# Transformer block with memory attention and routed mixture-of-experts feed-forward

A Trainium2 kernel in raw Bass, and a series of changes to it. Each change is traced through the code, then its result is given.

The kernel embeds 32 images of 37 tokens in 11 tiles of 111 tokens, runs causal attention with a per-head memory term, and applies a shared feed-forward part and a two-expert routed one. Many matrix products use fp16 high and low parts, and `PRODUCTS` lists the three kept pairs for each of two contraction blocks. The feed-forward part runs as 10 shared units followed by 26 slot units: the tensor engine fills up-projection banks, the scalar engine applies Silu, and the scalar and vector engines split the hidden values into `hid_hi` and `hid_lo`. The tensor engine then forms the down product, the vector engine scales it into `y`, and the gpsimd queue adds the slot rows to `out`. Every engine has its own program, and only counting semaphores such as `hid_ready`, `hid_acted`, `hi_ready`, `lo_ready` and `y_ready` order them.

## The inputs

The reference program's inputs, by name, type and shape:

~~~text
x: float32 [32, 3, 96, 96]
cls_tok: float32 [1, 1, 256]
L0_tok_W: float32 [256, 768]
L0_tok_b: float32 [256]
L0_attn_Wq: float32 [256, 256]
L0_attn_Wk: float32 [256, 256]
L0_attn_Wv: float32 [256, 256]
L0_attn_Wo: float32 [256, 256]
L0_attn_bo: float32 [256]
L0_attn_betas: float32 [1, 4, 1, 1]
L0_attn_mem: float32 [4, 64, 64]
L0_attn_z: float32 [4, 64, 1]
L0_ffn_shared_w1: float32 [1024, 256]
L0_ffn_shared_w2: float32 [256, 1024]
L0_ffn_experts_w1: float32 [8, 1024, 256]
L0_ffn_experts_w2: float32 [8, 256, 1024]
L0_ffn_gate_w: float32 [8, 256]
~~~

## The kernel

This version passes the check below. Parts that the changes do not touch are left out, as marked.

~~~python
from contextlib import ExitStack
import concourse.bass as bass
from concourse import mybir
ALU = mybir.AluOpType
ACT = mybir.ActivationFunctionType
F32 = mybir.dt.float32
F16 = mybir.dt.float16
U32 = mybir.dt.uint32
I32 = mybir.dt.int32
AX_X = mybir.AxisListType.X
P = 128
IMAGES, SEQ, D = 32, 37, 256
PER_TILE = 3
T = PER_TILE * SEQ
NT = -(-IMAGES // PER_TILE)
TOKENS = IMAGES * SEQ
LAST = TOKENS - (NT - 1) * T
HEADS, HD = 4, 64
KC = D // P
PATCH = 768
PC = PATCH // P
EXPERTS, HIDDEN = 8, 1024
HC = HIDDEN // P
SLOT_TILES = (2 * TOKENS + EXPERTS * (P - 1)) // P
EPS = 1e-5
ROUND = 1.5 * 2.0 ** 23
X_SCALE, W_SCALE, H_SCALE, G_SCALE = 64.0, 64.0, 16.0, 2.0 ** 14
CHUNK = 1024
CHUNKS = 4
UP_CHUNKS = 2
ACT_HI = 8
EW = CHUNKS * 2 * CHUNK
STAGES = 6
EARLY = 4
EMBED_PARTS = 3
WARM = 37
RING = 7
PATCH_RING = 3
ROWS = 4
POOL_ROWS = 5
DVE_XLN = (0, 1, 2, NT - 2)
PRODUCTS = ((0, 0, 0), (0, 0, 1), (0, 1, 0), (0, 1, 1), (1, 0, 0), (1, 0, 1))
UNITS = 10
UNIT = -(-TOKENS // UNITS)
def build(nc, patches, w_embed, embed_bias, w_qk, w_v, w_o, out_bias, betas, mem_z, w_ffn, w_gate,
          ident, ident16, causal, before, valid, token_id, dummy_id, lower, iota, steps, out):
    x_rows = nc.dram_tensor("x_rows", [NT * T, 2 * D], F16, kind="Internal").ap()
    with ExitStack() as ctx:
        def sb(name, shape, dt=F32):
            return ctx.enter_context(nc.sbuf_tensor(name, shape, dt))
        def sem(name):
            return ctx.enter_context(nc.semaphore(name))
        bank = [ctx.enter_context(nc.psum_tensor(f"bank{i}", [P, 512], F32)) for i in range(8)]
# ... lines 54 to 102 left out
        PATCH_CHUNK = EARLY * CHUNKS + used[0] // CHUNK
# ... lines 104 to 231 left out
        w_hi = sem("w_hi")
        w_lo = sem("w_lo")
        slot_rows_in = [sem(f"slot_rows_in{i}") for i in range(4)]
        x_turned = sem("x_turned")
        x_t_ready = sem("x_t_ready")
        hid_ready = sem("hid_ready")
        hid_acted = sem("hid_acted")
        hi_ready = sem("hi_ready")
        lo_ready = sem("lo_ready")
        last_up = sem("last_up")
        last_acted = sem("last_acted")
        last_hi = sem("last_hi")
        last_lo = sem("last_lo")
        y_ready = sem("y_ready")
        y_half = sem("y_half")
        y_scaled = sem("y_scaled")
        shared_out = [sem(f"shared_out{i}") for i in range(3)]
        added = sem("added")
        def staged(eng, c):
            eng.wait_ge(stage_in[c % STAGES], 16 * (c // STAGES + 1))
        NCHUNK = (EXPERTS + 1) * CHUNKS
        STEPS = NT + 5
        STEP_CHUNKS = [0, 0, 0, 1, 1, 1, 1, 1, 1, 1, 1, 1]
        STEP_CHUNKS += [0] * (STEPS - len(STEP_CHUNKS))
        FRONT_CHUNKS = sum(STEP_CHUNKS)
        DRAIN_CHUNKS = 4
# ... lines 258 to 263 left out
        LATE_SHARED = [0, 0, 0, 0, 1, 1, 1, 2, 2, 2]
        LATE_SLOT = [2, 2, 2, 2, 2, 2, 2]
        LATE_COUNTS = LATE_SHARED + LATE_SLOT
# ... lines 267 to 272 left out
        def wait_split(eng, chunks):
            eng.wait_ge(w_lo, chunks)
# ... lines 275 to 277 left out
        def hi_of(c):
            return pair_of(c, 0)
        def lo_of(c):
            return pair_of(c, 1)
        def staged_of(c):
            return stage[:, c % STAGES].rearrange("p (g d) -> p g d", d=D)
        def w_rows(c):
            return w_ffn[c // CHUNKS, :, CHUNK * (c % CHUNKS):CHUNK * (c % CHUNKS + 1)]
# ... lines 286 to 289 left out
        def y_place(j):
            return 2 if j == SLOT_TILES - 1 else j % 2
        block = ctx.enter_context(nc.Block())
        def rows_bank(t):
            return bank[3] if t < NT - 3 else bank[0]
        def logits_in(t):
            at = bank[1] if t <= NT - 7 else bank[6]
            return at[0:T, D:D + 2 * EXPERTS]
        def up_bank(n, half_):
            return 1 + 4 * half_ if n < UNITS else 2 * (n % 2) + half_
        def down_bank(n):
# ... lines 301 to 303 left out
        def tokens_of(n):
            return min(UNIT, TOKENS - n * UNIT)
        def last_tile(n):
            return (n * UNIT + tokens_of(n) - 1) // T
        @block.sync
        def _(sp):
# ... lines 310 to 322 left out
            for part_ in range(EMBED_PARTS):
                each = PC // EMBED_PARTS
                sp.dma_start(s_we[:, part_ * each:(part_ + 1) * each].rearrange("p a b -> p (a b)"),
                             w_embed[:, part_ * each * D:(part_ + 1) * each * D]
                             ).then_inc(embed_in[part_], 16)
            sp.dma_start(s_eb[0:T], embed_bias).then_inc(bias_in, 16)
            load_patches(1)
            sp.dma_start(id16[:], ident16).then_inc(ident_in, 16)
            load_patches(2)
            sp.dma_start(stage[:, 4], w_qk).then_inc(w_qk_in, 16)
            sp.dma_start(stage[:, 5, 0:KC * D], w_v).then_inc(w_v_in, 16)
            sp.dma_start(s_ob[0:T], out_bias).then_inc(out_bias_in, 16)
            load_patches(3)
            for dst, src in ((s_causal[0:T], causal), (s_id, ident), (s_beta, betas),
                             (s_mem_z.rearrange("p a b -> p (a b)"), mem_z),
                             (s_wo.rearrange("p a b -> p (a b)"), w_o),
                             (s_wg.rearrange("p a b -> p (a b)"), w_gate)):
                sp.dma_start(dst, src).then_inc(attn_in, 16)
            load_patches(4)
            for dst, src in ((s_before[0:T], before), (s_valid[0:T], valid), (s_tid[0:T], token_id),
                             (s_dummy[:], dummy_id), (s_lower[0:T], lower), (s_iota[:], iota),
                             (s_steps[0:T], steps)):
                sp.dma_start(dst, src).then_inc(route_in, 16)
            sp.wait_ge(dummy_zero, 1)
            sp.dma_start(out[TOKENS:TOKENS + P], y[:, 2]).then_inc(dummy_out, 16)
# ... lines 348 to 365 left out
        def _(pe):
# ... lines 367 to 383 left out
            def turn_prob(t):
                pe.wait_ge(prob_ready, t + 1)
                if t >= 1:
                    pe.wait_ge(prob_t_ready, t)
                for hd in range(HEADS):
                    mm = nc.tensor.transpose(bank[2][0:T, hd * T:(hd + 1) * T],
                                             prob[0:T, t % 2, hd * T:(hd + 1) * T], s_id[0:T, 0:T])
                mm.then_inc(prob_turned, 1)
            def turn_attn(t):
                pe.wait_ge(attn_ready, t + 1)
                if t >= 1:
                    pe.wait_ge(attn_t_ready, t)
                if t >= 2:
                    pe.wait_ge(x2_t_ready, min(t - 1, NT - 3))
                for k in range(KC):
                    mm = nc.tensor.transpose(bank[3][:, k * T:(k + 1) * T],
                                             attn[0:T, t % 2, k * P:(k + 1) * P], s_id[0:T, 0:T])
                mm.then_inc(attn_turned, 1)
            def turn_xln(t):
                pe.wait_ge(xln_lo_ready, t + 1)
                if t == 0:
                    pe.wait_ge(ident_in, 16)
                    pe.wait_ge(h_ready, 2)
                if t >= 1:
                    pe.wait_ge(xln_t_ready, t)
                if t >= 6:
                    pe.wait_ge(top_done, t - 5)
                for q in range(4):
                    mm = nc.tensor.transpose(bank[1][:].bitcast(F16)[:, q * 128:q * 128 + T],
                                             xln_pair[0:T, t % 2, q * P:(q + 1) * P], id16[0:T, 0:T])
                mm.then_inc(xln_turned, 1)
            def embed(t):
# ... lines 416 to 425 left out
                mm.then_inc(embed_ready, 1)
            def turn_rows(t):
                pe.wait_ge(row_lo_ready, t + 1)
                if t < NT - 3:
                    pe.wait_ge(attn_t_ready, t + 2)
                else:
                    pe.wait_ge(attn_ready, NT)
                if t >= 1:
                    pe.wait_ge(x2_t_ready, t)
                for q in range(4):
                    mm = nc.tensor.transpose(rows_bank(t)[:].bitcast(F16)[:, q * 128:q * 128 + T],
                                             rows[0:T, t % ROWS, q * P:(q + 1) * P], id16[0:T, 0:T])
                mm.then_inc(x2_turned, 1)
            def project_qk(t):
                pe.wait_ge(xln_t_ready, t + 1)
                if t == 0:
                    pe.wait_ge(proj_lo, 1)
                if t >= 1:
                    pe.wait_ge(qk_copied, t)
                for o in range(4):
                    for n, (w, x, k) in enumerate(PRODUCTS):
                        mm = nc.tensor.matmul(bank[5][:, o * T:(o + 1) * T],
                                              w_qk16[:, k, w, o * P:(o + 1) * P],
                                              xln_t[:, t % 2, 2 * x + k], start=(n == 0), stop=(n == 5))
                mm.then_inc(qk_ready, 1)
            def project_v(t):
                if t == 0:
                    pe.wait_ge(proj_lo, 2)
                if t >= 1:
                    pe.wait_ge(v_copied, t)
                if t == NT - 1:
                    pe.wait_ge(top_done, t - 4)
                for n, (x, w, k) in enumerate(PRODUCTS):
                    mm = nc.tensor.matmul(bank[6][0:T, 0:D], xln_t[:, t % 2, 2 * x + k], w_v16[:, k, w],
                                          start=(n == 0), stop=(n == 5))
                mm.then_inc(v_ready, 1)
# ... lines 462 to 477 left out
            def project_out(t):
                pe.wait_ge(attn_t_ready, t + 1)
                pe.wait_ge(h_ready, min(t + 7, NT))
                if t >= 1:
                    pe.wait_ge(h2_ready, t)
                for k in range(KC):
                    mm = nc.tensor.matmul(bank[4][0:T, D:2 * D], attn_t[:, t % 2, k], s_wo[:, k],
                                          start=(k == 0), stop=(k == KC - 1))
                mm.then_inc(wo_ready, 1)
            def logits(t):
                pe.wait_ge(x2_t_ready, t + 1)
                if t == 0:
                    pe.wait_ge(gate_pair_ready, 1)
                if t <= NT - 7:
                    pe.wait_ge(xln_t_ready, t + 6)
                else:
                    pe.wait_ge(v_copied, min(t + 5, NT))
                if t >= 1:
                    pe.wait_ge(top_done, t)
                both = logits_in(t)
                for k in range(KC):
                    nc.tensor.matmul(both, x2_t[:, k, t * T:(t + 1) * T],
                                     gate_pair[:, k].rearrange("p a b -> p (a b)"),
                                     start=(k == 0), stop=False)
                    mm = nc.tensor.matmul(both[:, 0:EXPERTS], x2_t[:, 2 + k, t * T:(t + 1) * T],
                                          gate_pair[:, k, 0], start=False, stop=(k == KC - 1))
                mm.then_inc(logits_ready, 1)
            def turn(src):
                for q in range(4):
                    mm = nc.tensor.transpose(bank[4][:].bitcast(F16)[:, q * P:(q + 1) * P],
                                             src[:, q * P:(q + 1) * P], id16[:])
                mm.then_inc(x_turned, 1)
            def up_half(n, half_, m, base, x_of):
# ... lines 511 to 519 left out
                mm.then_inc(hid_ready, 1)
            def shared_up(n, half_):
                m = tokens_of(n)
                if n == 0:
                    wait_split(pe, CHUNKS)
                    if half_ == 0:
                        pe.wait_ge(xln_t_ready, NT)
                    else:
                        pe.wait_ge(qk_copied, NT)
                else:
                    pe.wait_ge(hid_acted, 2 * (n - 1) + half_ + 1)
                pe.wait_ge(x2_t_ready, last_tile(n) + 1)
                up_half(n, half_, m, 0, lambda q: x2_t[:, q, n * UNIT:n * UNIT + m])
            def shared_down(n, half_):
                pe.wait_ge(lo_ready, 2 * n + half_ + 1)
                if half_ == 0:
                    if n == 0:
                        pe.wait_ge(prob_t_ready, NT)
                    elif n < 5:
                        pe.wait_ge(y_scaled, n)
                    elif n == 5:
                        pe.wait_ge(top_done, NT)
                        pe.wait_ge(v_copied, NT)
                    else:
                        pe.wait_ge(y_scaled, n - 1)
                for c in range(4 * half_, 4 * half_ + 4):
                    shared_chunk(n, c)
# ... lines 547 to 576 left out
                embed(s + 2)
                if 0 <= s - 3:
                    mix_values(s - 3)
                if s == 0 or s >= 3:
                    turn_xln(s)
                if 0 <= s - 5:
                    turn_rows(s - 5)
                if 0 <= s - 4:
                    project_out(s - 4)
            s = NT - 2
            turn_prob(s - 3)
            logits(s - 6)
            project_qk(s - 1)
            turn_attn(s - 4)
            scores(s - 2)
            project_v(s - 1)
            project_out(s - 4)
            turn_xln(s)
            mix_values(s - 3)
            def ranks():
                pe.wait_ge(members_ready, 1)
                pe.wait_ge(attn_ready, NT)
                pe.wait_ge(route_in, 7 * 16)
                pe.wait_ge(ones_ready, 1)
                flat = bank[7][0:T, 0:(NT + 1) * 8]
                nc.tensor.matmul(flat, s_before[0:T, :], member[0:T].rearrange("p a b -> p (a b)"),
                                 start=True, stop=False)
                for t in range(NT):
                    later = flat[:, (t + 1) * 8:].rearrange("p (a b) -> p a b", b=8)
                    src = member[0:T, t:t + 1, :].broadcast_to([T, NT - t, 8])
                    mm = nc.tensor.matmul(later, ones[0:T, :], src, start=False, stop=(t == NT - 1))
                mm.then_inc(ranks_ready, 1)
            def inverse():
                pe.wait_ge(tables_ready, 1)
                pe.wait_ge(tile_values_ready, 1)
                for a in range(2 * NT):
                    mm = nc.tensor.matmul(bank[7][:, 0:5 * SLOT_TILES], in_row[0:T, a],
                                          in_tile[0:T, a].rearrange("p c b -> p (c b)"),
                                          start=(a == 0), stop=(a == 2 * NT - 1))
                mm.then_inc(inverse_ready, 1)
            def narrow_chunk(n, b, base, c):
                if n == UNITS + SLOT_TILES - 1 and c >= 4:
                    if c % 2 == 0:
                        pe.wait_ge(last_lo, c // 2 - 1)
                elif c % 4 == 0:
                    pe.wait_ge(lo_ready, 2 * n + c // 4 + 1)
                at = base + 2 * KC * CHUNK + c * 2 * D
                for hid, w in ((hid_hi, 0), (hid_hi, 1), (hid_lo, 0)):
                    mm = nc.tensor.matmul(bank[5 + b][:, 0:D], hid[:, b, c * P:(c + 1) * P],
                                          weights[:, bass.ds(at + w * D, D)],
                                          start=(c == 0 and hid is hid_hi and w == 0),
                                          stop=(c == HC - 1 and hid is hid_lo))
                if c == HC - 1:
                    mm.then_inc(y_ready, 1)
            turn_prob(NT - 4)
            turn_rows(NT - 7)
            project_qk(NT - 2)
            logits(NT - 7)
            turn_attn(NT - 5)
            scores(NT - 3)
            project_v(NT - 2)
            project_out(NT - 5)
            turn_xln(NT - 1)
            mix_values(NT - 4)
            turn_rows(NT - 6)
            turn_prob(NT - 3)
            logits(NT - 6)
# ... lines 644 to 669 left out
            project_out(NT - 1)
            turn_rows(NT - 3)
            shared_up(2, 0)
            logits(NT - 3)
            shared_up(2, 1)
            shared_down(1, 0)
            turn_rows(NT - 2)
            shared_down(1, 1)
            logits(NT - 2)
            turn_rows(NT - 1)
            shared_up(3, 0)
            logits(NT - 1)
            shared_up(3, 1)
            for n in range(4, UNITS):
                shared_down(n - 2, 0)
                shared_down(n - 2, 1)
                if n == 8:
                    inverse()
                shared_up(n, 0)
                if n == 4:
                    ranks()
                shared_up(n, 1)
            base_of = {}
            def know(j):
                base_of[j] = nc.values_load_multi_w_load_instructions(
                    expert_of[0:1, j:j + 1], engines=[mybir.EngineType.PE], min_val=EW, max_val=EXPERTS * EW,
                    skip_runtime_bounds_check_because="an expert's number is clamped to 1..EXPERTS where "
                                                      "expert_of is written")[1][0]
            def rows_of(j):
                pe.wait_ge(slot_rows_in[j % 4], 16 * (j // 4 + 1))
                if j == 0:
                    pe.wait_ge(h2_ready, NT)
                turn(slot_rows[:, j % 4])
            shared_down(UNITS - 2, 0)
            rows_of(0)
            shared_down(UNITS - 2, 1)
            pe.wait_ge(experts_known, 1)
            know(0)
            know(1)
            def up_chunk(n, b, m, base, c):
                to = bank[4] if n == UNITS + SLOT_TILES - 1 and c >= 6 else bank[2 * b + c // 4]
                o = to[:, c % 4 * P:c % 4 * P + m]
                col = c * P
                for k in range(KC):
                    for w, x in ((0, 0), (0, 1), (1, 0)):
                        mm = nc.tensor.matmul(
                            o, weights[:, bass.ds(base + 2 * k * CHUNK + 2 * (col - col % D)
                                                  + w * D + col % D, P)],
                            x_t[:, b, (2 * x + k) * P:(2 * x + k) * P + m],
                            start=(k == 0 and w + x == 0), stop=(k == 1 and w == 1))
                if n == UNITS + SLOT_TILES - 1 and c >= 4:
                    if c % 2 == 1:
                        mm.then_inc(last_up, 1)
                elif c % 4 == 3:
                    mm.then_inc(hid_ready, 1)
            def down_chunk(n, b, m, base, c):
                if c % 4 == 0:
                    pe.wait_ge(lo_ready, 2 * n + c // 4 + 1)
                at = base + 2 * KC * CHUNK + c * 2 * D
                nc.tensor.matmul(bank[5 + b][0:m, :], hid_hi[:, b, c * P:c * P + m],
                                 weights[:, bass.ds(at, 2 * D)], start=(c == 0), stop=False)
                mm = nc.tensor.matmul(bank[5 + b][0:m, 0:D], hid_lo[:, b, c * P:c * P + m],
                                      weights[:, bass.ds(at, D)], start=False, stop=(c == HC - 1))
                if c == HC - 1:
                    mm.then_inc(y_ready, 1)
            def first_slot():
                wait_split(pe, CHUNKS + UP_CHUNKS)
                n = UNITS
                pe.wait_ge(x_t_ready, 1)
                for c in range(HC):
                    up_chunk(n, 0, P, base_of[0], c)
                    if c == 5:
                        rows_of(1)
                    if c % 4 == 0:
                        pe.wait_ge(lo_ready, 2 * (UNITS - 1) + c // 4 + 1)
                    if c == 0:
                        pe.wait_ge(y_scaled, UNITS - 2)
                    shared_chunk(UNITS - 1, c)
                pe.wait_ge(y_scaled, UNITS - 1)
            def slot_step(j):
                this_expert, last_expert = base_of[j], base_of[j - 1]
                if j < EXPERTS:
                    wait_split(pe, (j + 1) * CHUNKS + UP_CHUNKS)
                n, b = UNITS + j, j % 2
                pe.wait_ge(x_t_ready, j + 1)
                for c in range(HC):
                    up_chunk(n, b, P, this_expert, c)
                    if c == 4 and j + 1 < SLOT_TILES:
                        rows_of(j + 1)
                        know(j + 1)
                    if c == 0 and j <= EXPERTS:
                        wait_split(pe, (j + 1) * CHUNKS)
                    down_chunk(n - 1, 1 - b, P, last_expert, c)
            def late_slot(j):
                this_expert, last_expert = base_of[j], base_of[j - 1]
                n, b = UNITS + j, j % 2
                pe.wait_ge(x_t_ready, j + 1)
                for c in range(HC):
                    up_chunk(n, b, P, this_expert, c)
                    if 1 <= c <= HC // 2:
                        narrow_chunk(n - 1, 1 - b, last_expert, 2 * c - 2)
                        narrow_chunk(n - 1, 1 - b, last_expert, 2 * c - 1)
                    if c == HC // 2 and j + 1 < SLOT_TILES:
                        rows_of(j + 1)
                        know(j + 1)
            first_slot()
            for j in range(1, SLOT_TILES - 2):
                slot_step(j)
            late_slot(SLOT_TILES - 2)
            late_slot(SLOT_TILES - 1)
            for c in range(HC):
                narrow_chunk(UNITS + SLOT_TILES - 1, (SLOT_TILES - 1) % 2, base_of[SLOT_TILES - 1], c)
        @block.scalar
        def _(act):
            def exps(t):
                act.wait_ge(max_ready, t + 1)
                if t >= 2:
                    act.wait_ge(prob_turned, t - 1)
                for hd in range(HEADS):
# ... lines 789 to 799 left out
            def copy_prob_t(t):
                act.wait_ge(prob_turned, t + 1)
                if t >= 2:
                    act.wait_ge(mixed_ready, t - 1)
                nc.scalar.copy(prob_t[0:T, t % 2], bank[2][0:T, 0:HEADS * T]).then_inc(prob_t_ready, 1)
            def copy_attn_t(t):
                act.wait_ge(attn_turned, t + 1)
# ... lines 807 to 816 left out
            def copy_qk(t):
# ... lines 818 to 820 left out
                nc.scalar.mul(qk_t[:, t % 2].rearrange("p a b -> p (a b)"),
                              bank[5][:, 0:4 * T], 1.0 / (X_SCALE * W_SCALE)).then_inc(qk_copied, 1)
            def copy_v(t):
                act.wait_ge(v_ready, t + 1)
                if t >= 3:
                    act.wait_ge(mixed_ready, t - 2)
                nc.scalar.mul(v[0:T, t % 3, :, 0:HD],
                              bank[6][0:T, 0:D].rearrange("p (a b) -> p a b", b=HD),
                              1.0 / (X_SCALE * W_SCALE)).then_inc(v_copied, 1)
            def tanh_q(t):
                act.wait_ge(qk_copied, t + 1)
                if t >= 2:
                    act.wait_ge(sq_ready, t - 1)
                nc.scalar.activation(q_den[:, t % 2].rearrange("p a b -> p (a b)"),
                                     qk_t[:, t % 2, 0:2].rearrange("p a b -> p (a b)"),
                                     ACT.Tanh, scale=0.5).then_inc(q_tanh_ready, 1)
                act.wait_ge(q_tanh_ready, t + 1)
                nc.scalar.activation(q_den[:, t % 2].rearrange("p a b -> p (a b)"),
                                     q_den[:, t % 2].rearrange("p a b -> p (a b)"),
                                     ACT.Copy, scale=-0.5, bias=0.5).then_inc(q_den_ready, 1)
            def split_hi(c):
                staged(act, c)
                nc.scalar.mul(hi_of(c), staged_of(c), W_SCALE).then_inc(w_hi, 1)
            def norm1(t):
                act.wait_ge(rstd1, t + 1)
                if t >= 6:
                    act.wait_ge(rstd2, t - 5)
                if t >= 2:
                    act.wait_ge(xln_turned, t - 1)
                at = slice(2 * (t % 2), 2 * (t % 2) + 1)
                for dst in (xln[0:T, t % 2], xln_pair[0:T, t % 2, 0:D]):
                    last = nc.scalar.activation(dst, h[0:T, t % RING], ACT.Identity, scale=rstd[0:T, at],
                                                bias=shift[0:T, at])
                last.then_inc(xln_ready, 1)
            def norm2(t):
                if t >= NT - 2:
                    act.wait_ge(last_rstd, t - NT + 3)
                else:
                    act.wait_ge(rstd2, t + 1)
                if t >= 2:
                    act.wait_ge(row_lo_ready, t - 1)
                at = slice(2 * (t % 2) + 1, 2 * (t % 2) + 2)
                if t >= ROWS:
                    act.wait_ge(x2_turned, t - ROWS + 1)
                    act.wait_ge(rows_out[t % ROWS], 16 * (t // ROWS))
                for dst in (xln2[0:T, t % 2], rows[0:T, t % ROWS, 0:D]):
                    last = nc.scalar.activation(dst, h2[0:T, t % 4], ACT.Identity, scale=rstd[0:T, at],
                                                bias=shift[0:T, at])
                last.then_inc(row_hi_ready, 1)
            def tanh_gaps():
                act.wait_ge(gap_ready, 1)
                nc.scalar.activation(gate_gap[0:T, 1], gate_gap[0:T, 0],
                                     ACT.Tanh, scale=0.5 / (X_SCALE * W_SCALE)).then_inc(gap_tanh, 1)
            def silu_half(n, m, half_):
                act.wait_ge(hid_ready, 2 * n + half_ + 1)
                if n >= 1:
                    act.wait_ge(lo_ready, 2 * n + half_ - 1)
                d_ = act_out[:, half_].rearrange("p (a b) -> p a b", b=P)[:, :, 0:m]
                s_ = bank[up_bank(n, half_)][:].rearrange("p (a b) -> p a b", b=P)[:, :, 0:m]
                nc.scalar.activation(d_, s_, ACT.Silu,
                                     scale=1.0 / (X_SCALE * W_SCALE)).then_inc(hid_acted, 1)
            def hidden_hi(n, half_):
                m = tokens_of(n) if n < UNITS else P
                act.wait_ge(hid_acted, 2 * n + half_ + 1)
                if n >= 2 and half_ == 0:
                    act.wait_ge(y_ready, n - 1)
                src = act_out[:, half_].rearrange("p (a b) -> p a b", b=P)[:, :, 0:m]
                dst = hid_hi[:, n % 2, half_ * 512:half_ * 512 + 512].rearrange("p (a b) -> p a b", b=P)[:, :, 0:m]
                nc.scalar.mul(dst, src, H_SCALE).then_inc(hi_ready, 1)
            def shared_silu(n, half_):
                silu_half(n, tokens_of(n), half_)
            act.wait_ge(w_qk_in, 16)
            nc.scalar.mul(w_qk16[:, :, 0], qk_stage, W_SCALE).then_inc(proj_hi, 1)
            act.wait_ge(w_v_in, 16)
            nc.scalar.mul(w_v16[:, :, 0], v_stage, W_SCALE).then_inc(proj_hi, 1)
            for s in range(NT + 1):
                if s == 2:
                    act.wait_ge(attn_in, 6 * 16)
                    nc.scalar.activation(keep[:, HEADS:], s_beta, ACT.Exp,
                                         scale=-1.0).then_inc(beta_exp, 1)
                    nc.scalar.mul(gate_pair[:, :, 0], s_wg, W_SCALE).then_inc(gate_hi, 1)
                if 0 <= s - 3:
                    copy_prob_t(s - 3)
# ... lines 904 to 930 left out
            def drain_hi(n):
                split_hi(FRONT_CHUNKS + n)
            def late_hi(n):
                for c in late_at(n):
                    if c == PATCH_CHUNK:
                        act.wait_ge(experts_known, 1)
                    if c == EXPERTS * CHUNKS:
                        act.wait_ge(inverse_ready, 1)
                    split_hi(c)
# ... lines 940 to 991 left out
            for j in range(SLOT_TILES - 1):
                silu_half(UNITS + j, P, 0)
                if j < ACT_HI:
                    hidden_hi(UNITS + j, 0)
                copy_x_t(j + 1)
                silu_half(UNITS + j, P, 1)
                if j < ACT_HI:
                    hidden_hi(UNITS + j, 1)
                late_hi(UNITS + j)
            def last_silu(part_):
                n = UNITS + SLOT_TILES - 1
                act.wait_ge(last_up, part_ + 1)
                at = slice(part_ * 2 * P, part_ * 2 * P + 2 * P)
                nc.scalar.activation(act_out[:, 1, at], bank[4 if part_ else up_bank(n, 1)][:, at], ACT.Silu,
                                     scale=1.0 / (X_SCALE * W_SCALE)).then_inc(last_acted, 1)
            silu_half(UNITS + SLOT_TILES - 1, P, 0)
            act.wait_ge(lo_ready, 2 * (UNITS + SLOT_TILES - 1))
            hidden_hi(UNITS + SLOT_TILES - 1, 0)
            last_silu(0)
            last_silu(1)
        @block.gpsimd
        def _(pool):
            steps_done = [0]
            def link(ins):
                steps_done[0] += 1
                ins.then_inc(pool_step, 1)
                pool.wait_ge(pool_step, steps_done[0])
            def inv_std(t, src, done, slot):
                pool.wait_ge(src, t + 1)
                v_, y_ = var_eps[0:T, slot:slot + 1], newton[0:T, 0, slot:slot + 1]
                t_, a_ = newton[0:T, 1, slot:slot + 1], newton[0:T, 2, slot:slot + 1]
# ... lines 1023 to 1029 left out
            def inv_std_pair(t1, t2):
# ... lines 1031 to 1040 left out
                nc.gpsimd.tensor_tensor(shift[0:T, at], n_, mv[0:T, at, 0], ALU.mult).then_inc(rstd1, 1)
                nc.gpsimd.tensor_scalar(rstd[0:T, at], n_, -1.0, None, ALU.mult).then_inc(rstd2, 1)
            def last_root(t):
                slot = 2 * (t % 2) + 1
# ... lines 1045 to 1054 left out
            def xln_lo(t):
                pool.wait_ge(xln_ready, t + 1)
                pool.wait_ge(xln_lo_ready, t)
                nc.gpsimd.tensor_tensor(xln_pair[0:T, t % 2, D:], xln[0:T, t % 2], xln_pair[0:T, t % 2, 0:D],
                                        ALU.subtract).then_inc(xln_lo_ready, 1)
            def row_lo(t):
                pool.wait_ge(row_hi_ready, t + 1)
                nc.gpsimd.tensor_tensor(rows[0:T, t % ROWS, D:2 * D], xln2[0:T, t % 2],
                                        rows[0:T, t % ROWS, 0:D], ALU.subtract).then_inc(row_lo_ready, 1)
            nc.gpsimd.memset(ones[:], 1.0).then_inc(ones_ready, 1)
            link(nc.gpsimd.memset(half[:], -0.5))
# ... lines 1066 to 1115 left out
            for j in range(SLOT_TILES):
# ... lines 1117 to 1121 left out
                nc.gpsimd.indirect_dma_start(
                    out=out, out_offset=bass.IndirectOffsetOnAxis(ap=add_id[:, j:j + 1], axis=0),
                    in_=y[:, y_place(j)], in_offset=None, compute_op=ALU.add).then_inc(added, 16)
        @block.vector
        def _(dve):
# ... lines 1127 to 1131 left out
            def max_score(t):
# ... lines 1133 to 1138 left out
                last.then_inc(max_ready, 1)
            def layer_stats(src, slot, done):
                link(nc.vector.bn_stats(stats[0:T, slot % 2], src))
                nc.vector.bn_aggr(mv[0:T, slot], stats[0:T, slot % 2]).then_inc(done, 1)
# ... lines 1143 to 1159 left out
            def heads(ap):
                return ap.rearrange("p (a b) -> p a b", b=HD)
# ... lines 1162 to 1185 left out
            def residual(t):
# ... lines 1187 to 1194 left out
                layer_stats(h2[0:T, t % 4], 2 * (t % 2) + 1, stats2)
            def proj_lo_of(n, dst, src):
                dve.wait_ge(proj_hi, n + 1)
                nc.vector.scalar_tensor_tensor(out=dst[:, :, 1], in0=src, scalar=W_SCALE, in1=dst[:, :, 0],
                                               op0=ALU.mult, op1=ALU.subtract).then_inc(proj_lo, 1)
            def xln_lo(t):
                dve.wait_ge(xln_ready, t + 1)
                dve.wait_ge(xln_lo_ready, t)
                nc.vector.tensor_tensor(xln_pair[0:T, t % 2, D:], xln[0:T, t % 2], xln_pair[0:T, t % 2, 0:D],
                                        ALU.subtract).then_inc(xln_lo_ready, 1)
            def last_inv_std(t):
                slot = 2 * (t % 2) + 1
# ... lines 1207 to 1212 left out
                nc.vector.tensor_scalar(shift[0:T, slot:slot + 1], a_, mv[0:T, slot, 0:1], 0.5 * X_SCALE,
                                        ALU.mult, ALU.mult).then_inc(last_rstd, 1)
            def row_lo(t):
                dve.wait_ge(row_hi_ready, t + 1)
                if t == POOL_ROWS:
                    dve.wait_ge(row_lo_ready, t)
                nc.vector.tensor_tensor(rows[0:T, t % ROWS, D:2 * D], xln2[0:T, t % 2],
                                        rows[0:T, t % ROWS, 0:D],
                                        ALU.subtract).then_inc(row_lo_ready, 1)
            logit = sb("logit", [P, 8])
            def top2(t):
# ... lines 1224 to 1234 left out
            def split_hidden(n, b, m, half_):
                dve.wait_ge(hid_acted, 2 * n + half_ + 1)
                if n >= 2 and half_ == 0:
                    dve.wait_ge(y_ready, n - 1)
                src = act_out[:, half_].rearrange("p (a b) -> p a b", b=P)[:, :, 0:m]
                def four(ap):
                    return ap[:, b, half_ * 512:half_ * 512 + 512].rearrange(
                        "p (a b) -> p a b", b=P)[:, :, 0:m]
                if n >= UNITS + ACT_HI and (n < UNITS + SLOT_TILES - 1 or half_):
                    nc.vector.tensor_scalar(four(hid_hi), src, H_SCALE, None, ALU.mult).then_inc(hi_ready, 1)
                dve.wait_ge(hi_ready, 2 * n + half_ + 1)
                nc.vector.scalar_tensor_tensor(out=four(hid_lo), in0=src, scalar=H_SCALE,
                                               in1=four(hid_hi), op0=ALU.mult,
                                               op1=ALU.subtract).then_inc(lo_ready, 1)
# ... lines 1249 to 1407 left out
            def slot_tables():
# ... lines 1409 to 1418 left out
                link(nc.vector.tensor_scalar(slot_gate[:], gate_sum[:],
                                             1.0 / (G_SCALE * H_SCALE * W_SCALE), None, ALU.mult))
            def output(n, b, m, dst, scale):
                dve.wait_ge(y_ready, n + 1)
                nc.vector.tensor_scalar(dst, bank[5 + b][0:m, 0:D], scale, None,
                                        ALU.mult).then_inc(y_half, 1)
                dve.wait_ge(y_half, n - UNITS + 1)
                nc.vector.scalar_tensor_tensor(out=dst, in0=bank[5 + b][0:m, D:2 * D], scalar=scale,
                                               in1=dst, op0=ALU.mult, op1=ALU.add).then_inc(y_scaled, 1)
            def last_y(j):
                n = UNITS + j
                dve.wait_ge(y_ready, n + 1)
                nc.vector.tensor_scalar(y[:, y_place(j)], bank[5 + j % 2][:, 0:D], slot_gate[:, j:j + 1], None,
                                        ALU.mult).then_inc(y_scaled, 1)
            def shared_y(n):
                if n >= 3:
                    dve.wait_ge(shared_out[n % 3], 16 * (n // 3))
                m = tokens_of(n)
                dve.wait_ge(y_ready, n + 1)
                nc.vector.tensor_scalar(y[0:m, n % 3], bank[down_bank(n)][0:m, 0:D],
                                        1.0 / (H_SCALE * W_SCALE), None, ALU.mult).then_inc(y_scaled, 1)
            def drain_lo(n):
                split_lo(FRONT_CHUNKS + n)
            def late_lo(n):
                for c in late_at(n):
                    split_lo(c)
# ... lines 1445 to 1513 left out
            late_lo(9)
            def slot_y(j):
                output(UNITS + j, j % 2, P, y[:, j % 2], slot_gate[:, j:j + 1])
            for j in range(SLOT_TILES - 1):
                split_hidden(UNITS + j, j % 2, P, 0)
                if j == 0:
                    shared_y(UNITS - 1)
                elif j >= ACT_HI:
                    dve.wait_ge(added, 16 * (j - 2))
                    if j == SLOT_TILES - 2:
                        last_y(j - 1)
                    else:
                        slot_y(j - 1)
                split_hidden(UNITS + j, j % 2, P, 1)
                if j == 1:
                    late_lo(UNITS + j)
                    for q in range(3):
                        dve.wait_ge(shared_out[q], 16 * len(range(q, UNITS, 3)))
                if 1 <= j < ACT_HI:
                    if j >= 3:
                        dve.wait_ge(added, 16 * (j - 2))
                    slot_y(j - 1)
                if j != 1:
                    late_lo(UNITS + j)
            j = SLOT_TILES - 1
            dve.wait_ge(added, 16 * (j - 2))
            last_y(j - 1)
            split_hidden(UNITS + j, j % 2, P, 0)
            for part_ in range(2):
                at = slice(512 + part_ * 2 * P, 512 + part_ * 2 * P + 2 * P)
                src = act_out[:, 1, part_ * 2 * P:part_ * 2 * P + 2 * P]
                dve.wait_ge(last_acted, part_ + 1)
                nc.vector.tensor_scalar(hid_hi[:, j % 2, at], src, H_SCALE, None, ALU.mult).then_inc(last_hi, 1)
                dve.wait_ge(last_hi, part_ + 1)
                nc.vector.scalar_tensor_tensor(out=hid_lo[:, j % 2, at], in0=src, scalar=H_SCALE,
                                               in1=hid_hi[:, j % 2, at], op0=ALU.mult,
                                               op1=ALU.subtract).then_inc(last_lo, 1)
            last_y(SLOT_TILES - 1)
def kernel(x, cls_tok, L0_tok_W, L0_tok_b, L0_attn_Wq, L0_attn_Wk, L0_attn_Wv, L0_attn_Wo, L0_attn_bo,
           L0_attn_betas, L0_attn_mem, L0_attn_z, L0_ffn_shared_w1, L0_ffn_shared_w2,
           L0_ffn_experts_w1, L0_ffn_experts_w2, L0_ffn_gate_w):
    import ml_dtypes
    import numpy as np
    import concourse.bacc as bacc
    from concourse.bass_utils import run_bass_kernel_spmd
    f32 = np.float32
    def fold(w):
        k, n = w.shape
        return w.reshape(k // P, P, n).transpose(1, 0, 2).reshape(P, -1)
    px = np.asarray(x).reshape(IMAGES, 3, 6, 16, 6, 16).transpose(0, 2, 4, 1, 3, 5).reshape(IMAGES, 36, PATCH)
    padded = np.zeros((NT * PER_TILE, SEQ, PATCH), f32)
    padded[:IMAGES, 1:] = px
    patches = padded.reshape(NT, T, PC, P).transpose(0, 3, 2, 1).reshape(NT, P, PC * T)
    eb = np.concatenate([np.asarray(cls_tok).reshape(1, D), np.broadcast_to(L0_tok_b, (SEQ - 1, D))])
    embed_bias = np.concatenate([eb] * PER_TILE)
    wq, wk = np.asarray(L0_attn_Wq).T, np.asarray(L0_attn_Wk).T
    turned = np.arange(D).reshape(HEADS, HD)[:, ::-1].reshape(-1)
    w_qk = np.concatenate([wq[:, turned], wk[:, turned]], axis=1)
    mem = np.zeros((P, KC, P), f32)
    z = np.zeros((P, KC, 2), f32)
    for hd in range(HEADS):
        at = slice(HD * (hd % 2), HD * (hd % 2) + HD)
        mem[at, hd // 2, at] = np.asarray(L0_attn_mem)[hd, ::-1]
        z[at, hd // 2, hd % 2] = np.asarray(L0_attn_z)[hd, ::-1, 0]
    w1 = np.concatenate([np.asarray(L0_ffn_shared_w1)[None], np.asarray(L0_ffn_experts_w1)])
    w2 = np.concatenate([np.asarray(L0_ffn_shared_w2)[None], np.asarray(L0_ffn_experts_w2)])
    n = EXPERTS + 1
    w1 = w1.transpose(0, 2, 1).reshape(n, KC, P, HIDDEN).transpose(0, 2, 1, 3).reshape(n, P, KC * HIDDEN)
    w2 = w2.transpose(0, 2, 1).reshape(n, HC, P, D).transpose(0, 2, 1, 3).reshape(n, P, HC * D)
    tok = np.arange(T)
    same = tok[:, None] // SEQ == tok[None, :] // SEQ
    causal = np.where(same & (tok[None, :] <= tok[:, None]), 0.0, -1e30)
    causal = np.concatenate([causal, causal], axis=1).astype(ml_dtypes.bfloat16)
# ... lines 1587 to 1605 left out
    for name, a in ins.items():
        a = np.ascontiguousarray(a)
        arrays[f"in_{name}"] = a
        args[name] = nc.dram_tensor(f"in_{name}", a.shape, mybir.dt.from_np(a.dtype), kind="ExternalInput").ap()
    out = nc.dram_tensor("out_rows", (TOKENS + P, D), F32, kind="ExternalOutput").ap()
# ... lines 1611 to 1614 left out
~~~

## The check

Each version is built for the chip and then run in the instruction-level simulator with its race detector on. The run must end, and the outputs must be finite and agree with the reference within bounds. A version can fail by a data race (a PSUM bank conflict among them), a semaphore race, a deadlock, NaN or inf, wrong values, a read of memory that it has not written, or a refusal by the build. The simulator fills memory that was never written with NaN and refuses most reads of bytes that still belong to an earlier tile.

## Change 1, to the kernel above

~~~diff
--- before.py
+++ after.py
@@ -707,8 +707,7 @@
             know(0)
             know(1)
             def up_chunk(n, b, m, base, c):
-                to = bank[4] if n == UNITS + SLOT_TILES - 1 and c >= 6 else bank[2 * b + c // 4]
-                o = to[:, c % 4 * P:c % 4 * P + m]
+                o = bank[2 * b + c // 4][:, c % 4 * P:c % 4 * P + m]
                 col = c * P
                 for k in range(KC):
                     for w, x in ((0, 0), (0, 1), (1, 0)):
@@ -1001,11 +1000,12 @@
             def last_silu(part_):
                 n = UNITS + SLOT_TILES - 1
                 act.wait_ge(last_up, part_ + 1)
+                if part_ == 0:
+                    act.wait_ge(lo_ready, 2 * n)
                 at = slice(part_ * 2 * P, part_ * 2 * P + 2 * P)
-                nc.scalar.activation(act_out[:, 1, at], bank[4 if part_ else up_bank(n, 1)][:, at], ACT.Silu,
+                nc.scalar.activation(act_out[:, 1, at], bank[up_bank(n, 1)][:, at], ACT.Silu,
                                      scale=1.0 / (X_SCALE * W_SCALE)).then_inc(last_acted, 1)
             silu_half(UNITS + SLOT_TILES - 1, P, 0)
-            act.wait_ge(lo_ready, 2 * (UNITS + SLOT_TILES - 1))
             hidden_hi(UNITS + SLOT_TILES - 1, 0)
             last_silu(0)
             last_silu(1)
~~~

The change keeps all of the last unit's `up_chunk` output in `bank[2 * b + c // 4]` instead of `bank[4]` from c = 6, and moves the scalar engine's `lo_ready` wait from before `hidden_hi` into `last_silu(0)`. Two things are to be checked: whether chunks 6 and 7 are never written while `last_silu(0)` reads that bank, and whether `hi_ready` still counts the halves of `hid_hi` in order.

With 26 slot tiles the last unit is n = 35 with b = 1, so chunks 4 to 7 all go to `bank[3]`. Chunk 5 raises `last_up` to 1, and `late_slot` issues chunks 6 and 7 behind it with no wait. `last_silu(0)` reads `bank[3]` at that count, and its `lo_ready` wait of 70 concerns unit 34. The Trainium skill's page "PSUM — Partial Sum Buffer" forbids two engines on one bank even at different columns, so this place is faulty.

Another fault is met sooner, because `hidden_hi` stands ahead of `last_silu(0)` on the scalar queue. In `split_hidden` the vector engine raises `hi_ready` to 70 for unit 34's second half and then waits for 70. `hidden_hi` of unit 35 raises the same semaphore behind `hid_acted` 71, `y_ready` 34 and, through `silu_half`, `hid_ready` 71 and `lo_ready` 69. Those cover unit 33, unit 34's first half, and up chunk 3, which is issued before `narrow_chunk` waits for `lo_ready` 70.

Nothing places this increment after the vector engine's wait. It can itself lift the count from 69 to 70 and release that wait early: a semaphore race on `hi_ready`.

Verdict: it fails with a semaphore race.

Result: the version failed with a semaphore race.

~~~text
SemaphoreRace: Activation (I-11336) increments semaphore 198:hi_ready from 70 to 71 and is not ordered after DVE (I-13025)'s wait for it >= 70, which can be met by DVE (I-13023) (incremented it to 70) and also by this update: on hardware the wait may pass after either.
~~~

## Change 2, to the kernel above

~~~diff
--- before.py
+++ after.py
@@ -707,8 +707,7 @@
             know(0)
             know(1)
             def up_chunk(n, b, m, base, c):
-                to = bank[4] if n == UNITS + SLOT_TILES - 1 and c >= 6 else bank[2 * b + c // 4]
-                o = to[:, c % 4 * P:c % 4 * P + m]
+                o = bank[2 * b + c // 4][:, c % 4 * P:c % 4 * P + m]
                 col = c * P
                 for k in range(KC):
                     for w, x in ((0, 0), (0, 1), (1, 0)):
~~~

The change makes `up_chunk` write every chunk of the last unit to `bank[2 * b + c // 4]`, with `last_silu` left as printed. Two things are to be checked: whether `last_silu(1)` reads the bank that chunks 6 and 7 of the last unit are written to, and whether the tensor engine stays off the bank that `last_silu(0)` is reading.

`last_silu(1)` selects `bank[4 if part_ else up_bank(n, 1)]`, which is `bank[4]`, columns 256 to 511. The last unit is n = 35 with b = 1, so chunks 6 and 7 now go to `bank[2 * b + c // 4]`, which is `bank[3]`, at columns 256 and 384. The second Silu therefore takes numbers that are not this unit's up product. That is a fault too, and it comes behind `last_silu(0)` on the scalar queue.

`last_silu(0)` reads `bank[3]`, columns 0 to 255, after `act.wait_ge(last_up, part_ + 1)`, a count of 1. `up_chunk` raises `last_up` at c = 5 and again at c = 7. In `late_slot` the `narrow_chunk` calls end at c = 4, so chunks 5, 6 and 7 follow one another with no wait, and chunks 6 and 7 write `bank[3]` while the scalar engine may be reading it.

The Trainium skill's page "PSUM — Partial Sum Buffer" says that two engines on one bank and quadrant collide even at disjoint columns. No semaphore orders this read against those writes, so there is a data race on `bank[3]`, met before the wrong columns are used.

Verdict: it fails with a data race.

Result: the version failed with a data race.

~~~text
PsumBankConflict: PSUM bank conflict (core 0): Activation READ(bank3) and the earlier PE WRITE(bank3) both use PSUM bank 3, partitions 0-31, and nothing orders them: the earlier instruction is PE instruction #3304 and engine Activation is only synchronized with PE instructions through #3295. Two engines may not access one 2048-byte PSUM bank within the same 32-partition quadrant at the same time, reads included and whether or not their bytes overlap (here partitions 0-127 on PE and 0-127 on Activation): the bank is one single-ported RAM per partition and the hardware does not arbitrate. On trn2 the NEFF runs to completion and NRT reports TRAINIUM_NC_ERROR_TYPE_PSUM_COLLISION (NRT_EXEC_COMPLETED_WITH_ERR, code 1004), a colliding read can return corrupted data and a colliding Activation or DVE write is mostly dropped; measured for every pairing of a PE write, an Activation read or write and a DVE read or write in one block, clean across quadrants and across banks. Order the two with a semaphore wait, or put them on different banks. (neuron-cc's scheduler fences such pairs, in a pass concourse does not run; Tile serializes the accesses to each PSUM bank.)
[cut]
~~~

## Change 3, to the kernel above

~~~diff
--- before.py
+++ after.py
@@ -39,7 +39,7 @@
 ROWS = 4
 POOL_ROWS = 5
 DVE_XLN = (0, 1, 2, NT - 2)
-PRODUCTS = ((0, 0, 0), (0, 0, 1), (0, 1, 0), (0, 1, 1), (1, 0, 0), (1, 0, 1))
+PRODUCTS = ((1, 0, 0), (1, 0, 1), (0, 1, 0), (0, 1, 1), (0, 0, 0), (0, 0, 1))
 UNITS = 10
 UNIT = -(-TOKENS // UNITS)
 def build(nc, patches, w_embed, embed_bias, w_qk, w_v, w_o, out_bias, betas, mem_z, w_ffn, w_gate,
@@ -238,10 +238,6 @@
         hid_acted = sem("hid_acted")
         hi_ready = sem("hi_ready")
         lo_ready = sem("lo_ready")
-        last_up = sem("last_up")
-        last_acted = sem("last_acted")
-        last_hi = sem("last_hi")
-        last_lo = sem("last_lo")
         y_ready = sem("y_ready")
         y_half = sem("y_half")
         y_scaled = sem("y_scaled")
@@ -615,10 +611,7 @@
                                           start=(a == 0), stop=(a == 2 * NT - 1))
                 mm.then_inc(inverse_ready, 1)
             def narrow_chunk(n, b, base, c):
-                if n == UNITS + SLOT_TILES - 1 and c >= 4:
-                    if c % 2 == 0:
-                        pe.wait_ge(last_lo, c // 2 - 1)
-                elif c % 4 == 0:
+                if c % 4 == 0:
                     pe.wait_ge(lo_ready, 2 * n + c // 4 + 1)
                 at = base + 2 * KC * CHUNK + c * 2 * D
                 for hid, w in ((hid_hi, 0), (hid_hi, 1), (hid_lo, 0)):
@@ -707,8 +700,7 @@
             know(0)
             know(1)
             def up_chunk(n, b, m, base, c):
-                to = bank[4] if n == UNITS + SLOT_TILES - 1 and c >= 6 else bank[2 * b + c // 4]
-                o = to[:, c % 4 * P:c % 4 * P + m]
+                o = bank[2 * b + c // 4][:, c % 4 * P:c % 4 * P + m]
                 col = c * P
                 for k in range(KC):
                     for w, x in ((0, 0), (0, 1), (1, 0)):
@@ -717,10 +709,7 @@
                                                   + w * D + col % D, P)],
                             x_t[:, b, (2 * x + k) * P:(2 * x + k) * P + m],
                             start=(k == 0 and w + x == 0), stop=(k == 1 and w == 1))
-                if n == UNITS + SLOT_TILES - 1 and c >= 4:
-                    if c % 2 == 1:
-                        mm.then_inc(last_up, 1)
-                elif c % 4 == 3:
+                if c % 4 == 3:
                     mm.then_inc(hid_ready, 1)
             def down_chunk(n, b, m, base, c):
                 if c % 4 == 0:
@@ -760,23 +749,19 @@
                     if c == 0 and j <= EXPERTS:
                         wait_split(pe, (j + 1) * CHUNKS)
                     down_chunk(n - 1, 1 - b, P, last_expert, c)
-            def late_slot(j):
+            def last_slot(j):
                 this_expert, last_expert = base_of[j], base_of[j - 1]
                 n, b = UNITS + j, j % 2
                 pe.wait_ge(x_t_ready, j + 1)
                 for c in range(HC):
                     up_chunk(n, b, P, this_expert, c)
-                    if 1 <= c <= HC // 2:
-                        narrow_chunk(n - 1, 1 - b, last_expert, 2 * c - 2)
-                        narrow_chunk(n - 1, 1 - b, last_expert, 2 * c - 1)
-                    if c == HC // 2 and j + 1 < SLOT_TILES:
-                        rows_of(j + 1)
-                        know(j + 1)
+                    if c < HC // 2:
+                        narrow_chunk(n - 1, 1 - b, last_expert, 2 * c)
+                        narrow_chunk(n - 1, 1 - b, last_expert, 2 * c + 1)
             first_slot()
-            for j in range(1, SLOT_TILES - 2):
+            for j in range(1, SLOT_TILES - 1):
                 slot_step(j)
-            late_slot(SLOT_TILES - 2)
-            late_slot(SLOT_TILES - 1)
+            last_slot(SLOT_TILES - 1)
             for c in range(HC):
                 narrow_chunk(UNITS + SLOT_TILES - 1, (SLOT_TILES - 1) % 2, base_of[SLOT_TILES - 1], c)
         @block.scalar
@@ -998,17 +983,10 @@
                 if j < ACT_HI:
                     hidden_hi(UNITS + j, 1)
                 late_hi(UNITS + j)
-            def last_silu(part_):
-                n = UNITS + SLOT_TILES - 1
-                act.wait_ge(last_up, part_ + 1)
-                at = slice(part_ * 2 * P, part_ * 2 * P + 2 * P)
-                nc.scalar.activation(act_out[:, 1, at], bank[4 if part_ else up_bank(n, 1)][:, at], ACT.Silu,
-                                     scale=1.0 / (X_SCALE * W_SCALE)).then_inc(last_acted, 1)
-            silu_half(UNITS + SLOT_TILES - 1, P, 0)
-            act.wait_ge(lo_ready, 2 * (UNITS + SLOT_TILES - 1))
-            hidden_hi(UNITS + SLOT_TILES - 1, 0)
-            last_silu(0)
-            last_silu(1)
+            for half_ in range(2):
+                silu_half(UNITS + SLOT_TILES - 1, P, half_)
+                if half_ == 0:
+                    hidden_hi(UNITS + SLOT_TILES - 1, 0)
         @block.gpsimd
         def _(pool):
             steps_done = [0]
@@ -1520,10 +1498,7 @@
                     shared_y(UNITS - 1)
                 elif j >= ACT_HI:
                     dve.wait_ge(added, 16 * (j - 2))
-                    if j == SLOT_TILES - 2:
-                        last_y(j - 1)
-                    else:
-                        slot_y(j - 1)
+                    slot_y(j - 1)
                 split_hidden(UNITS + j, j % 2, P, 1)
                 if j == 1:
                     late_lo(UNITS + j)
@@ -1539,15 +1514,7 @@
             dve.wait_ge(added, 16 * (j - 2))
             last_y(j - 1)
             split_hidden(UNITS + j, j % 2, P, 0)
-            for part_ in range(2):
-                at = slice(512 + part_ * 2 * P, 512 + part_ * 2 * P + 2 * P)
-                src = act_out[:, 1, part_ * 2 * P:part_ * 2 * P + 2 * P]
-                dve.wait_ge(last_acted, part_ + 1)
-                nc.vector.tensor_scalar(hid_hi[:, j % 2, at], src, H_SCALE, None, ALU.mult).then_inc(last_hi, 1)
-                dve.wait_ge(last_hi, part_ + 1)
-                nc.vector.scalar_tensor_tensor(out=hid_lo[:, j % 2, at], in0=src, scalar=H_SCALE,
-                                               in1=hid_hi[:, j % 2, at], op0=ALU.mult,
-                                               op1=ALU.subtract).then_inc(last_lo, 1)
+            split_hidden(UNITS + j, j % 2, P, 1)
             last_y(SLOT_TILES - 1)
 def kernel(x, cls_tok, L0_tok_W, L0_tok_b, L0_attn_Wq, L0_attn_Wk, L0_attn_Wv, L0_attn_Wo, L0_attn_bo,
            L0_attn_betas, L0_attn_mem, L0_attn_z, L0_ffn_shared_w1, L0_ffn_shared_w2,
~~~

The change reorders `PRODUCTS`, handles the last unit's second half through the ordinary semaphores, and replaces the two `late_slot` calls with one more `slot_step` and `last_slot`. Two things are to be checked: whether `hidden_hi` for the last unit raises `hi_ready` only after the previous unit's second half has, and whether each unit's `slot_y` or `last_y` matches the columns its down products fill.

Unit 34's second half raises `hi_ready` to 70 in `split_hidden`, which waits for 70 and then raises `lo_ready` to 70. `hidden_hi` of unit 35 follows `silu_half`, which waits for `hid_ready` 71, raised by up chunk 3. In `last_slot` the step c = 2 calls `narrow_chunk` with chunk 4 of unit 34, whose wait is 2 * 34 + 1 + 1 = 70 on `lo_ready`. Chunk 3 stands behind that wait on the tensor queue, so `hi_ready` goes to 71 after the vector engine's wait for 70. The vector engine waits for 71 in the first half of unit 35 before raising 72 itself.

`slot_step` now runs to j = 24, so `down_chunk` fills both column halves for units up to 33, and the loop's `slot_y(j - 1)` adds both halves for slots 0 to 23. Its `y_half` wait for unit 33 is 24, the 24th increment. Units 34 and 35 use `narrow_chunk`, which fills columns 0 to D, and `last_y` reads just those. `PRODUCTS` keeps its six entries, and `start` and `stop` in `project_qk` and `project_v` go by position.

Verdict: it passes the check.

Result: the version passed the check.

## Change 4, on top of change 3

~~~diff
--- before.py
+++ after.py
@@ -39,7 +39,7 @@
 ROWS = 4
 POOL_ROWS = 5
 DVE_XLN = (0, 1, 2, NT - 2)
-PRODUCTS = ((1, 0, 0), (1, 0, 1), (0, 1, 0), (0, 1, 1), (0, 0, 0), (0, 0, 1))
+PRODUCTS = ((0, 0, 0), (0, 0, 1), (0, 1, 0), (0, 1, 1), (1, 0, 0), (1, 0, 1))
 UNITS = 10
 UNIT = -(-TOKENS // UNITS)
 def build(nc, patches, w_embed, embed_bias, w_qk, w_v, w_o, out_bias, betas, mem_z, w_ffn, w_gate,
@@ -1534,14 +1534,13 @@
     eb = np.concatenate([np.asarray(cls_tok).reshape(1, D), np.broadcast_to(L0_tok_b, (SEQ - 1, D))])
     embed_bias = np.concatenate([eb] * PER_TILE)
     wq, wk = np.asarray(L0_attn_Wq).T, np.asarray(L0_attn_Wk).T
-    turned = np.arange(D).reshape(HEADS, HD)[:, ::-1].reshape(-1)
-    w_qk = np.concatenate([wq[:, turned], wk[:, turned]], axis=1)
+    w_qk = np.concatenate([wq, wk], axis=1)
     mem = np.zeros((P, KC, P), f32)
     z = np.zeros((P, KC, 2), f32)
     for hd in range(HEADS):
         at = slice(HD * (hd % 2), HD * (hd % 2) + HD)
-        mem[at, hd // 2, at] = np.asarray(L0_attn_mem)[hd, ::-1]
-        z[at, hd // 2, hd % 2] = np.asarray(L0_attn_z)[hd, ::-1, 0]
+        mem[at, hd // 2, at] = L0_attn_mem[hd]
+        z[at, hd // 2, hd % 2] = np.asarray(L0_attn_z)[hd, :, 0]
     w1 = np.concatenate([np.asarray(L0_ffn_shared_w1)[None], np.asarray(L0_ffn_experts_w1)])
     w2 = np.concatenate([np.asarray(L0_ffn_shared_w2)[None], np.asarray(L0_ffn_experts_w2)])
     n = EXPERTS + 1
~~~

The change restores the earlier order of `PRODUCTS` and drops the per-head reversal from the columns of `w_qk` and from the rows of `mem` and `z`. Two things are to be checked: whether `w_qk`, `mem` and `z` all use one feature order within each head, and whether the first and last entries of `PRODUCTS` still open and close each accumulation in `project_qk` and `project_v`.

Column 64 * hd + f of each half of `w_qk` is now feature f of head hd, for queries and keys alike. `project_qk` takes columns `o * P:(o + 1) * P` into block o, so a query feature lands in block hd // 2 at partition 64 * (hd % 2) + f. The host loop puts `L0_attn_mem[hd]` in rows `at` of block `hd // 2`, so row f sits at that same partition, and `z` uses the same index. In the version it starts from, all three held feature 63 - f there. The column index of `mem` was plain and stays plain. Each sum over features pairs f with f, in the scores and in the memory term.

`PRODUCTS` has six entries, and `start=(n == 0)` and `stop=(n == 5)` follow position. Entry (0, 0, 0) overwrites, and (1, 0, 1) closes as the fifth addition. The entries are the same set, symmetric in their first two fields, so both unpackings keep high-high, high-low and low-high for both k. `project_qk(0)` waits for `proj_lo` and `xln_t_ready` before its first product, whichever entry that is.

Verdict: it passes the check.

Result: the version passed the check.

## Change 5, on top of change 3

~~~diff
--- before.py
+++ after.py
@@ -1540,8 +1540,8 @@
     z = np.zeros((P, KC, 2), f32)
     for hd in range(HEADS):
         at = slice(HD * (hd % 2), HD * (hd % 2) + HD)
-        mem[at, hd // 2, at] = np.asarray(L0_attn_mem)[hd, ::-1]
-        z[at, hd // 2, hd % 2] = np.asarray(L0_attn_z)[hd, ::-1, 0]
+        mem[at, hd // 2, at] = L0_attn_mem[hd]
+        z[at, hd // 2, hd % 2] = np.asarray(L0_attn_z)[hd, :, 0]
     w1 = np.concatenate([np.asarray(L0_ffn_shared_w1)[None], np.asarray(L0_ffn_experts_w1)])
     w2 = np.concatenate([np.asarray(L0_ffn_shared_w2)[None], np.asarray(L0_ffn_experts_w2)])
     n = EXPERTS + 1
~~~

The change fills `mem` and `z` in the plain feature order of each head and leaves the columns of `w_qk` indexed by `turned`. Two things are to be checked: whether the query and key columns of `w_qk` share one feature order in the scores, and whether the rows of `mem` and `z` follow the feature order of the queries they multiply.

`turned` is `np.arange(D).reshape(HEADS, HD)[:, ::-1].reshape(-1)`, so column 64 * hd + f of both `wq[:, turned]` and `wk[:, turned]` holds feature 63 - f of head hd. Queries and keys carry the same permutation inside each head of 64. A score is a sum over those 64 features, and a sum does not depend on their order, so the scores hold.

`project_qk` puts column 64 * hd + f of the queries in block hd // 2 at partition 64 * (hd % 2) + f, so that partition carries query feature 63 - f. `tanh_q` works element by element and keeps the places. The new line `mem[at, hd // 2, at] = L0_attn_mem[hd]` puts memory row f at that same partition, and `z` puts its entry f there.

The memory product and its normaliser therefore pair query feature 63 - f with memory feature f. The two are equal for no whole f, since 63 is odd, so all 64 terms of every head are mispaired. Nothing stalls or races; the attention result carries wrong values.

Verdict: it gives wrong values.

Result: the version gave wrong values.

~~~text
output 0 (32, 37, 256): relative error 1.012e+00 (under 2e-2 is asked for); farthest at (18, 7, 26): -377.31793212890625 for 35966.30859375
~~~

## Change 6, on top of change 4

~~~diff
--- before.py
+++ after.py
@@ -1534,7 +1534,8 @@
     eb = np.concatenate([np.asarray(cls_tok).reshape(1, D), np.broadcast_to(L0_tok_b, (SEQ - 1, D))])
     embed_bias = np.concatenate([eb] * PER_TILE)
     wq, wk = np.asarray(L0_attn_Wq).T, np.asarray(L0_attn_Wk).T
-    w_qk = np.concatenate([wq, wk], axis=1)
+    turned = np.arange(D).reshape(HEADS, HD)[:, ::-1].reshape(-1)
+    w_qk = np.concatenate([wq[:, turned], wk[:, turned]], axis=1)
     mem = np.zeros((P, KC, P), f32)
     z = np.zeros((P, KC, 2), f32)
     for hd in range(HEADS):
~~~

The change indexes the query and key columns of `w_qk` by `turned`, which reverses the features within each head, and leaves `mem` and `z` as they are. Two things are to be checked: whether the rows of `mem` and `z` agree with the feature order of the projected queries, and whether queries and keys are permuted alike for the scores.

The host loop writes `mem[at, hd // 2, at] = L0_attn_mem[hd]`, so row f of head hd lies in block hd // 2 at partition 64 * (hd % 2) + f, and `z` has its entry f there. `project_qk` sends query column 64 * hd + f to that same block and partition. With `wq[:, turned]` this column is feature 63 - f of the head, and the element-wise `tanh_q` leaves it in place. Memory row f and normaliser entry f therefore meet query feature 63 - f. No whole f equals 63 - f, so all 64 features of each of the four heads are mispaired in both sums.

`wk[:, turned]` carries the same reversal. A score adds the products of query and key features over one head, feature 63 - f of one against feature 63 - f of the other, and the order of the terms does not matter. The scores hold.

Array shapes, transfers and semaphores are untouched, so the kernel runs to its end. The memory term and its normaliser are formed from the wrong pairs, and the output has wrong values.

Verdict: it gives wrong values.

Result: the version gave wrong values.

~~~text
output 0 (32, 37, 256): relative error 1.012e+00 (under 2e-2 is asked for); farthest at (18, 7, 26): -377.3240966796875 for 35966.30859375
~~~

## Change 7, on top of change 4

~~~diff
--- before.py
+++ after.py
@@ -39,7 +39,7 @@
 ROWS = 4
 POOL_ROWS = 5
 DVE_XLN = (0, 1, 2, NT - 2)
-PRODUCTS = ((0, 0, 0), (0, 0, 1), (0, 1, 0), (0, 1, 1), (1, 0, 0), (1, 0, 1))
+PRODUCTS = ((1, 0, 0), (1, 0, 1), (0, 1, 0), (0, 1, 1), (0, 0, 0), (0, 0, 1))
 UNITS = 10
 UNIT = -(-TOKENS // UNITS)
 def build(nc, patches, w_embed, embed_bias, w_qk, w_v, w_o, out_bias, betas, mem_z, w_ffn, w_gate,
@@ -579,6 +579,8 @@
                     turn_rows(s - 5)
                 if 0 <= s - 4:
                     project_out(s - 4)
+                if s == 0 or s >= 3:
+                    turn_xln(s)
             s = NT - 2
             turn_prob(s - 3)
             logits(s - 6)
@@ -588,6 +590,7 @@
             project_v(s - 1)
             project_out(s - 4)
             turn_xln(s)
+            turn_rows(s - 5)
             mix_values(s - 3)
             def ranks():
                 pe.wait_ge(members_ready, 1)
@@ -622,9 +625,8 @@
                 if c == HC - 1:
                     mm.then_inc(y_ready, 1)
             turn_prob(NT - 4)
-            turn_rows(NT - 7)
+            logits(NT - 7)
             project_qk(NT - 2)
-            logits(NT - 7)
             turn_attn(NT - 5)
             scores(NT - 3)
             project_v(NT - 2)
@@ -669,10 +671,10 @@
             turn_rows(NT - 2)
             shared_down(1, 1)
             logits(NT - 2)
+            shared_up(3, 0)
             turn_rows(NT - 1)
-            shared_up(3, 0)
+            shared_up(3, 1)
             logits(NT - 1)
-            shared_up(3, 1)
             for n in range(4, UNITS):
                 shared_down(n - 2, 0)
                 shared_down(n - 2, 1)
@@ -838,10 +840,7 @@
                                                 bias=shift[0:T, at])
                 last.then_inc(xln_ready, 1)
             def norm2(t):
-                if t >= NT - 2:
-                    act.wait_ge(last_rstd, t - NT + 3)
-                else:
-                    act.wait_ge(rstd2, t + 1)
+                act.wait_ge(rstd2, t + 1)
                 if t >= 2:
                     act.wait_ge(row_lo_ready, t - 1)
                 at = slice(2 * (t % 2) + 1, 2 * (t % 2) + 2)
~~~

The change reorders `PRODUCTS` and several tensor-engine calls, adds a `turn_xln(s)` call after `project_out` in the step loop, and makes `norm2` wait on `rstd2` for every tile. Two things are to be checked: whether `xln_turned` and `bank[1]` see exactly one turn per tile, and whether `rstd2` reaches `t + 1` for the last two tiles once their `rstd` and `shift` are written.

At s = 0 the step loop already calls `turn_xln(0)`. `turn_rows(s - 5)` and `project_out(s - 4)` are skipped, and the added lines call `turn_xln(0)` again directly behind it. Its wait `pe.wait_ge(xln_t_ready, t)` applies only for t >= 1, and its other waits passed in the first call. The first call raises `xln_turned` to 1, which announces the tile in `bank[1]`. The copy into `xln_t` that raises `xln_t_ready` must then read that bank, while the second call writes all four transposes there again.

The Trainium skill's page "PSUM — Partial Sum Buffer" says that a tensor-engine write and another engine's read of one bank collide. Nothing orders these two, so `bank[1]` has a data race in the first step, and `xln_turned` stands at 2 for one tile.

For t = 9 and 10, `last_inv_std` ends its `shift` write with `.then_inc(last_rstd, 1)`. `norm2` now waits on `rstd2`, which that write does not raise. This is a second fault, but those tiles come long after s = 0, so the race on `bank[1]` is met first.

Verdict: it fails with a data race.

Result: the version failed with a data race.

~~~text
PsumBankConflict: PSUM bank conflict (core 0): Activation READ(bank1) and the earlier PE WRITE(bank1) both use PSUM bank 1, partitions 0-31, and nothing orders them: the earlier instruction is PE instruction #63 and engine Activation is only synchronized with PE instructions through #59. Two engines may not access one 2048-byte PSUM bank within the same 32-partition quadrant at the same time, reads included and whether or not their bytes overlap (here partitions 0-127 on PE and 0-127 on Activation): the bank is one single-ported RAM per partition and the hardware does not arbitrate. On trn2 the NEFF runs to completion and NRT reports TRAINIUM_NC_ERROR_TYPE_PSUM_COLLISION (NRT_EXEC_COMPLETED_WITH_ERR, code 1004), a colliding read can return corrupted data and a colliding Activation or DVE write is mostly dropped; measured for every pairing of a PE write, an Activation read or write and a DVE read or write in one block, clean across quadrants and across banks. Order the two with a semaphore wait, or put them on different banks. (neuron-cc's scheduler fences such pairs, in a pass concourse does not run; Tile serializes the accesses to each PSUM bank.)
[cut]
~~~
